# A change to a kernel

A Trainium2 kernel in raw Bass. Each change is traced through the code before it is run; then its result is given, and at the end why.

## The inputs

From the reference program:

~~~python
kernel_name = 'mk_recurrent_d2_jaxref_r8_0a98ec'
~~~

The reference program's inputs, by name, type and shape:

~~~text
L0_attn_x: float32 [4, 512, 256]
L0_attn_wq: float32 [256, 2048]
L0_attn_wk: float32 [256, 512]
L0_attn_wv: float32 [256, 64]
L0_attn_wo: float32 [256, 256]
L0_ffn_w_gate_up: float32 [2048, 256]
L0_ffn_w_proj: float32 [256, 1024]
L1_attn_Wq: float32 [256, 256]
L1_attn_bq: float32 [256]
L1_attn_Wk: float32 [256, 256]
L1_attn_bk: float32 [256]
L1_attn_Wv: float32 [256, 256]
L1_attn_bv: float32 [256]
L1_attn_Wo: float32 [256, 256]
L1_attn_bo: float32 [256]
L1_ffn_W0: float32 [1024, 256]
L1_ffn_bias0: float32 [1024]
L1_ffn_W1: float32 [256, 1024]
L1_ffn_bias1: float32 [256]
~~~

## The kernel

This version passes the check below. Parts that the changes do not touch are left out, as marked.

~~~python
import numpy as np
import concourse.bass as bass
from concourse import mybir
from contextlib import ExitStack
F32 = mybir.dt.float32
F32R = mybir.dt.float32r
BF16 = mybir.dt.bfloat16
F16 = mybir.dt.float16
ALU = mybir.AluOpType
ACT = mybir.ActivationFunctionType
AX = mybir.AxisListType
P = 128
B, SEQ, DIM = 4, 512, 256
TT = SEQ // P
DC = DIM // P
EPS = 1e-5
NH, NKV, DQK, DV = 16, 4, 128, 16
REP = NH // NKV
WIN, FRONT = 64, 32
SCALE0 = 1.0 / float(np.sqrt(np.float32(DQK)))
QT = 32
NT = P // QT
# ... lines 23 to 25 left out
SLOT = 32
DVE1 = DV + 1
HID = 1024
HC = HID // P
GS = 64
EPS_RMS = float(np.finfo(np.float32).eps)
HD = 16
GH = 4
NG = NH // GH
SCALE1 = 1.0 / float(np.sqrt(HD))
HALF = 4 * HD
# ... lines 37 to 45 stand in the diff
    def __init__(self, sem, per):
        self.sem, self.per = sem, per
    def at(self, b, count):
        return b * self.per + count
def misc_jobs(b):
    jobs = []
    for s in range(NKV * TT):
        jobs += [("rope", r) for r in rope_at(s)] + ffn_at(b, s) + ([("ot", 0)] if s == OT_UNIT else [])
        if b == 0 and s in TURN_UNITS:
# ... lines 55 to 61 stand in the diff
    front = [("xt", 0, c) for c in range(DC)] + [("rope", r) for r in range(5)]
    order = [(0, name) for name in front + [("v0",)]]
    for b in range(B):
        following = [(b + 1, name) for name in front] if b + 1 < B else []
# ... lines 66 to 72 stand in the diff
    for b, name in order:
        if name[0] in PLACED:
            bank[b, name] = PLACED[name[0]][name[-1] % len(PLACED[name[0]])]
            if name == ("xt", 0, 0):
                turn = 1
        elif name in LENT:
# ... lines 79 to 82 left out
    before, last = {}, {}
    for job in order:
        before[job] = last.get(bank[job])
        last[bank[job]] = job
# ... lines 87 to 104 left out
def build(nc, A, out):
    ctx = ExitStack()
    with ctx:
        def sb(name, shape, dt=F32):
            return ctx.enter_context(nc.sbuf_tensor(name, shape, dt))
        def sem(name):
            return ctx.enter_context(nc.semaphore(name))
        def sig(name, per):
            return Signal(sem(name), per)
# ... lines 114 to 117 left out
        wpT = sb("wpT", [P, HC, DIM])
        w1q_sb = sb("w1q_sb", [P, DC, DIM])
        w1k_sb = sb("w1k_sb", [P, DC, DIM])
        w1v_sb = sb("w1v_sb", [P, DC, DIM])
# ... lines 122 to 128 stand in the diff
        b1_bc = sb("b1_bc", [P, DIM])
        cos_sb = sb("cos_sb", [P, SEQ])
        sin_sb = sb("sin_sb", [P, SEQ])
# ... lines 132 to 137 left out
        X = sb("X", [P, 2, TT, DIM])
# ... lines 139 to 145 left out
        H = sb("H", [P, HC, SEQ])
        th = sb("th", [P, 2, SEQ])
        H16 = H[:, :, :].bitcast(F16)
# ... lines 149 to 153 left out
        Qp = sb("Qp", [P, NPAIR, SEQ], F32R)
        Kp = sb("Kp", [P, NPAIR, SEQ], F32R)
        mones = sb("mones", [P, P], F32R)
        mrow = (xnT_hi, xnT_lo)
        mx1 = sb("mx1", [P, 2, 4 * GH])
# ... lines 159 to 164 left out
        def cut(at, *dims):
            n = int(np.prod(dims))
            names = "abcd"[:len(dims)]
            v = region[:, at:at + n]
            if len(dims) == 1:
                return v
            return v.rearrange(f"p ({' '.join(names)}) -> p {' '.join(names)}",
                               **{c: d for c, d in zip(names, dims)})
# ... lines 173 to 181 left out
        sq = cut(SQ_AT, 2, SEQ)
        F = cut(SQ_AT, TT, DIM)
        TE0 = cut(KT_AT, TT, DIM)
        P1 = cut(0, 8, SEQ)
        Tn = cut(4096, 2, HD, GH * (S16 // 2))
# ... lines 187 to 192 stand in the diff
        WCOL = 2 * HID * DIM // P + DIM * HID // P
        PIECE = 1024
        NGU, NPIECE = 2 * HID * DIM // P // PIECE, WCOL // PIECE
        PG = PIECE // GS
        TERN_ORDER = [0, 2, 1, 3, 4, 5]
# ... lines 198 to 210 left out
        fraw = [x_slot1, w1_flat[:, 0:2 * PIECE].bitcast(F32), x_slot1, th[:, :, :].rearrange("p t n -> p (t n)")]
        N_F = 4
        def ffn1_parts(n):
# ... lines 214 to 220 stand in the diff
        at = {job: n for n, job in enumerate(order)}
# ... lines 222 to 232 stand in the diff
        L0T = NKV * TT
        t_full = sig("t_full", L0T + L1S)
        o_full = sig("o_full", NKV + NG)
        x_loaded = [sig(f"x_loaded{k}", 16) for k in range(2)]
        wrope_loaded = [sig(f"wrope_loaded{k}", 16 * NKV) for k in range(5)]
        spilled = [sig(f"spilled{j}", N_SPILL * 16) for j in range(2)]
        dealt = [sig(f"dealt{g}", N_DEAL * 16) for g in range(NG)]
# ... lines 240 to 246 left out
        fraw_loaded = [sem(f"fraw_loaded{n}") for n in range(N_F)]
# ... lines 248 to 277 left out
        sg_step = sig("sg_step", 2 * TT)
        bias_part = sig("bias_part", TT)
        biased = sig("biased", TT)
# ... lines 281 to 286 stand in the diff
        mx1_done = sig("mx1_done", 4 * NH)
        nm1_ready = sig("nm1_ready", NG)
        mrhi_ready = sig("mrhi_ready", NG)
        mrlo_ready = sig("mrlo_ready", NG)
        p1_ready = sig("p1_ready", 4 * NH)
        e_ready = sig("e_ready", TT)
# ... lines 293 to 298 left out
        f_part, f_part_pool = sem("f_part"), sem("f_part_pool")
        f_part_act = sem("f_part_act")
        N_TAB, N_W, N_W1 = 3, 9, 4
        def released(name):
            kind, n = name[0], name[-1]
            return {
# ... lines 305 to 308 left out
                "ot": lambda: [(ot_ready, n + 1)],
                "rope": lambda: [(swap_done, 2 * n + 2)],
                "gate": lambda: [(gate_done, n + 1)],
# ... lines 312 to 318 stand in the diff
                "down": lambda: [(e_ready, n + 1)],
                "wo1": lambda: [(sg_step, TT + n + 1)],
            }[kind]()
        def misc(b, name):
            return misc_bank[bank_of[b, name]]
        def misc_take(pe, b, name):
            if before[b, name]:
                b0, earlier = before[b, name]
                for signal, count in released(earlier):
                    pe.wait_ge(signal.sem, signal.at(b0, count))
        def misc_done(ins, name):
            ins.then_inc(misc_full, 1)
        def misc_wait(eng, b, name):
            eng.wait_ge(misc_full, at[b, name] + 1)
# ... lines 333 to 337 left out
        def grouped(ap):
            return ap.rearrange("p (g e) -> p g e", e=GS)
        def spread(ap):
# ... lines 341 to 355 stand in the diff
                if b == 1:
                    sp.wait_ge(f_part_pool, 3)
                if b >= 2:
                    sp.wait_ge(out_stored[b % 2].sem, out_stored[b % 2].at(b // 2, 0))
                sp.dma_start(X[:, b % 2], A["x"][b].rearrange("(t p) d -> p t d", p=P))\
                    .then_inc(x_loaded[b % 2].sem, 16)
            def load_wrope(b, r):
                if r >= 5:
                    sp.wait_ge(cos_done.sem, cos_done.at(b, r - 4))
                elif b:
                    sp.wait_ge(cos_done.sem, cos_done.at(b - 1, 5 * NKV + r - 4))
                sp.dma_start(wrope[:, r % 5], A["wrope"][r].rearrange("(c p) n -> p c n", p=P))\
                    .then_inc(wrope_loaded[r % 5].sem, 16)
            def spill(b, half):
                for which in range(2):
# ... lines 371 to 381 stand in the diff
                for part, done in enumerate((mrhi_ready, mrlo_ready)):
                    sp.wait_ge(done.sem, done.at(b, g + 1))
                    for par in range(2):
                        row = par * HALF + part
                        sp.dma_start(mrow[g % 2][row:row + 1, :, :].bitcast(F32)
                                     .rearrange("o h (t c) -> o (h t) c", c=P),
                                     mr[par * 8:par * 8 + 8, part, :].bitcast(F32)).then_inc(m_loaded[g % 2].sem, 16)
            def store_values(b):
                sp.wait_ge(v0_ready.sem, v0_ready.at(b, 1))
                sp.dma_start(v_rows.rearrange("(t p) n -> p t n", p=P), V0[:, :, :]).then_inc(v0_stored.sem, 16)
            def load_windows(b):
                sp.wait_ge(v0_stored.sem, v0_stored.at(b, 16))
                for k in range(SPAN // QT):
                    src = v_rows[WIN + k * QT:WIN + k * QT + NWIN * QT].rearrange("(n p) d -> p n d", p=QT)
                    sp.dma_start(VW[k * QT:(k + 1) * QT, :, :], src).then_inc(vw_loaded.sem, 16)
                front = v_rows[0:FRONT].unsqueeze(1).broadcast_to([FRONT, NWIN, NKV * DVE1])
                sp.dma_start(VW[SPAN:P, :, :], front).then_inc(vw_loaded.sem, 16)
            def store(b, t):
                sp.wait_ge(x2_ready.sem, x2_ready.at(b, t + 1))
                sp.dma_start(out[b, t * P:(t + 1) * P, :], X[:, b % 2, t, :])\
                    .then_inc(out_stored[b % 2].sem, 16)
            def load_piece(n):
                i, rows = TERN_ORDER[n], PIECE // DIM
                if n >= 4:
                    sp.wait_ge(tern_act, 3 * (0 if n == 4 else 2) + 1)
# ... lines 407 to 412 left out
            def load_ffn1(n):
                if n == 0:
                    sp.wait_ge(tern_act, 3 * 4 + 1)
                elif n == 1:
                    sp.wait_ge(tern_ready, NPIECE)
                elif n == 2:
                    sp.wait_ge(f_part, 2)
                else:
                    sp.wait_ge(h_ready.sem, h_ready.at(0, HC))
# ... lines 422 to 436 left out
            for b in range(B):
# ... lines 438 to 448 left out
                if b == 0:
                    for n in range(N_F):
                        load_ffn1(n)
                if 0 < b < B - 1:
                    load_x(b + 1)
                for r in range(5) if b + 1 < B else ():
# ... lines 455 to 462 stand in the diff
                    max_rows(b, g)
            for t in range(TT):
                store(B - 1, t)
            for k in range(2):
                sp.wait_ge(out_stored[k].sem, out_stored[k].at(B // 2, 0))
        @block.gpsimd
        def _(pool):
            def chunks(ap):
                return ap.rearrange("(c p) n -> p c n", p=P)
            def rotate(b, r):
                g, i = r // 5, r % 5
                dst = rotated(g, i)
# ... lines 475 to 482 left out
            def squares(b, i):
# ... lines 484 to 492 left out
                add = nc.gpsimd.tensor_tensor(sq[:, 1, :], sq[:, 1, :], sq[:, 0, :], ALU.add)
                add.then_inc((sq_ready if i == HC - 1 else sq_step).sem, 1)
            def split_ffn1(n, k):
                pool.wait_ge(f_part_act, 2 * N_F - 4 + 2 * k + n - 1)
                if k == 1:
                    pool.wait_ge(f_part_pool, n - 1)
                parts = ffn1_parts(n)
                nc.gpsimd.tensor_tensor((fraw[n], parts[:, 2, :])[k], fraw[n], parts[:, k, :], ALU.subtract)\
                    .then_inc(f_part_pool, 1)
            def add_bias(b, t):
                pool.wait_ge(g_ready.sem, g_ready.at(b, TT + t + 1))
                nc.gpsimd.tensor_tensor(F[:, t, :], TE1[:, t, :], bo_bc[:, :], ALU.mult).then_inc(bias_part.sem, 1)
# ... lines 505 to 538 left out
        def _(act):
# ... lines 540 to 559 left out
            def turned_weights(k):
# ... lines 561 to 563 left out
                if n < NGU:
                    dst = wguT[:, :, n * 512:(n + 1) * 512]
                    src = src.rearrange("p (c n) -> p c n", c=DC)
                else:
                    j = 2 * (n - NGU)
                    dst = wpT[:, 2 * j:2 * j + 4, :]
                    src = src.rearrange("p (c n) -> p c n", c=4)
                nc.scalar.activation(dst, src, ACT.Copy).then_inc(wt_freed.sem, 1)
            def split_ffn1(n, k):
# ... lines 573 to 578 left out
                elif k == 1:
                    act.wait_ge(f_part_pool, n - 1)
                nc.scalar.activation(ffn1_parts(n)[:, k, :], fraw[n], ACT.Copy).then_inc(f_part_act, 1)
            def xnT_half(b, h):
                misc_wait(act, b, ("xh", h))
                src = misc(b, ("xh", h))[:, :].rearrange("p (c n) -> p c n", c=DC)
                nc.scalar.activation(xnT[:, :, h * 256:(h + 1) * 256], src, ACT.Copy).then_inc(xnT_ready.sem, 1)
            def xnT_copies(b):
                for c in range(DC):
                    name = ("xt", 0, c)
                    misc_wait(act, b, name)
# ... lines 590 to 603 left out
            def key_windows(b, g):
                act.wait_ge(rope_done.sem, rope_done.at(b, 5 * g + 1))
                if g:
                    act.wait_ge(s_full.sem, s_full.at(b, TT * g))
# ... lines 608 to 613 left out
            def exps(b, u):
                for i in range(NT):
                    act.wait_ge(mx0_done.sem, mx0_done.at(b, NT * u + i + 1))
                    nc.scalar.activation(Sm[:, u % 2, i, :], Sm[:, u % 2, i, :], ACT.Exp,
                                         bias=nb0[:, u % 2, i:i + 1], scale=-1.0)\
                        .then_inc(p0_ready.sem, 1)
            def turned_outputs(b, c):
                misc_wait(act, b, ("ot", c))
                nc.scalar.activation(OT0[:, c, :], misc(b, ("ot", c))[:, :], ACT.Copy).then_inc(ot_ready.sem, 1)
            def half_tanh(b, i):
                misc_wait(act, b, ("gate", i))
# ... lines 625 to 628 left out
            def high_part(b, j):
                misc_wait(act, b, ("qk", j))
                src = misc(b, ("qk", j))[:, :]
                dst = stage[j // 2][:, j % 2, 0, :]
                if j % 2 == 0:
                    src = src.rearrange("p (q s) -> p q s", s=S16)
# ... lines 635 to 640 stand in the diff
                    swap(b, r)
            front(0)
            for b in range(B):
                if b == 0:
                    prepare(1)
                    act.wait_ge(w_loaded, 16 * N_W)
                    nc.scalar.activation(bo_bc[:, :], bo_bc[:, :], ACT.Copy, scale=0.5).then_inc(bo_halved, 1)
# ... lines 648 to 668 left out
                for t in range(TT):
                    act.wait_ge(f_ready.sem, f_ready.at(b, t + 1))
                    nc.scalar.activation(TE0[:, t, :], F[:, t, :], ACT.Tanh, scale=0.5)\
                        .then_inc(te_ready.sem, 1)
                xnT_half(b, 0)
                xnT_half(b, 1)
                if b == 0:
# ... lines 676 to 686 stand in the diff
                def max_high(g):
                    misc_wait(act, b, ("mt", g))
                    nc.scalar.activation(mr[:, 0, :], misc(b, ("mt", g))[0:4 * GH, 0:P], ACT.Copy)\
                        .then_inc(mrhi_ready.sem, 1)
                def half_tanh1(t):
                    act.wait_ge(e_ready.sem, e_ready.at(b, t + 1))
# ... lines 693 to 701 stand in the diff
                    for i in range(4 * GH):
                        n = 4 * GH * g + i
# ... lines 704 to 711 stand in the diff
                    front(b + 1)
        @block.tensor
        def _(pe):
            pe.wait_ge(ident_loaded, 16)
            def turn_weights(k):
# ... lines 717 to 719 left out
                dst = misc(0, ("wt", k))[:, :].bitcast(BF16)
                for j in range(8):
# ... lines 722 to 725 left out
                    mm = nc.tensor.transpose(dst[:, j * P:(j + 1) * P], tern_q[:, at_:at_ + P], identb[:, :])
                misc_done(mm, ("wt", k))
            def turn_rows(b):
                for c in range(DC):
                    name = ("xt", 0, c)
                    misc_take(pe, b, name)
                    for t in range(TT):
                        if c == 0:
                            pe.wait_ge(xn_ready.sem, xn_ready.at(b, t + 1))
                        mm = nc.tensor.transpose(misc(b, name)[:, t * P:(t + 1) * P],
                                                 xn[:, t, c * P:(c + 1) * P], ident[:, :])
                    misc_done(mm, name)
            def turn_half(b, h):
# ... lines 739 to 741 left out
                for c in range(DC):
                    for t in range(2):
                        mm = nc.tensor.transpose(misc(b, name)[:, c * 256 + t * P:c * 256 + (t + 1) * P],
                                                 xn[:, 2 * h + t, c * P:(c + 1) * P], ident[:, :])
                misc_done(mm, name)
            def product(b, name, lhs, width=SEQ):
                misc_take(pe, b, name)
                for c in range(DC):
                    mm = nc.tensor.matmul(misc(b, name)[:, 0:width], lhs(c), xnT[:, c, :],
# ... lines 751 to 756 left out
            def values0(b):
# ... lines 758 to 760 left out
                for t in range(TT):
                    for c in range(DC):
                        mm = nc.tensor.matmul(misc(b, name)[:, t * w:(t + 1) * w], xnT[:, c, t * P:(t + 1) * P],
                                              wv_sb[:, c, :], start=(c == 0), stop=(c == DC - 1))
                misc_done(mm, name)
            def scores0(b, u):
# ... lines 767 to 776 left out
                for i in range(NT):
                    q = qT[:, g % 2, t * NT + i, :, :].rearrange("p h q -> p (h q)")
                    keys = kW[:, (t - 1) * NT + i, :] if t else kT[:, g % 2, 0:P]
                    mm = nc.tensor.matmul(s_bank[u % 2][:, i * P:(i + 1) * P], q, keys, start=True, stop=True)
                mm.then_inc(s_full.sem, 1)
            def turn_probs0(b, u):
# ... lines 783 to 787 left out
                for i in range(NT):
                    mm = nc.tensor.transpose(t_bank[u % 2][:, i * P:(i + 1) * P], Sm[:, u % 2, i, :], ident[:, :])
                mm.then_inc(t_full.sem, 1)
            def attend0(b, u):
# ... lines 792 to 799 left out
                for i in range(NT):
                    values = VW[:, (t - 1) * NT + i, :] if t else V0[:, 0, :]
                    mm = nc.tensor.matmul(o_bank[i * SLOT:i * SLOT + DVE1, t * P:(t + 1) * P],
# ... lines 803 to 806 left out
            def turn_outputs0(b, c):
# ... lines 808 to 810 left out
                for t in range(TT):
                    mm = nc.tensor.transpose(misc(b, name)[:, t * P:(t + 1) * P], O_rows[:, t, c * P:(c + 1) * P],
# ... lines 813 to 828 left out
            for b in range(B):
                def ffn_job(kind, i):
                    name, col = (kind, i), (kind == "up") * HID + i * P
                    misc_take(pe, b, name)
                    for n, (part, c) in enumerate((part, c) for part in (xnT_hi, xnT_lo) for c in range(DC)):
                        mm = nc.tensor.matmul(misc(b, name)[:, :], wguT[:, c, col:col + P], part[:, c, :],
# ... lines 835 to 840 left out
                def projected(t, first=0, last=HC):
# ... lines 842 to 845 left out
                    for c in range(first, last):
                        mm = nc.tensor.matmul(misc(b, ("proj", t))[:, 0:DIM], H[:, c, t * P:(t + 1) * P],
# ... lines 848 to 872 left out
                for n in range(TT):
                    mm = nc.tensor.matmul(misc(b, ("proj", 0))[:, DIM + n:DIM + n + 1], sq[:, 1, n * P:(n + 1) * P],
                                          ones1[:, :], start=True, stop=True)
                misc_done(mm, ("proj", 0))
                def output0(t):
                    rows = slice(t * P, (t + 1) * P)
# ... lines 879 to 894 left out
                def qk_half(j, h):
# ... lines 896 to 899 left out
                    for c in range(DC):
                        mm = nc.tensor.matmul(misc(b, ("qk", j))[:, cols], w[:, c, (j // 2) * P:(j // 2 + 1) * P],
# ... lines 902 to 904 left out
                def values1(j, t):
# ... lines 906 to 908 left out
                    for c in range(DC):
                        mm = nc.tensor.matmul(misc(b, ("v1", j))[:, t * DIM:(t + 1) * DIM],
# ... lines 911 to 919 left out
                values1(0, 1)
                pe.wait_ge(xnT_ready.sem, xnT_ready.at(b, DC + 2))
                for j in range(4):
# ... lines 923 to 950 stand in the diff
                    if m % (4 * GH) == 0:
                        g = m // (4 * GH)
                        pe.wait_ge(dealt[g].sem, dealt[g].at(b, N_DEAL * 16))
                    scores1(m)
                    scores1(m + 1)
                def turn_max(g):
                    pe.wait_ge(nm1_ready.sem, nm1_ready.at(b, g + 1))
                    misc_take(pe, b, ("mt", g))
                    misc_done(nc.tensor.transpose(misc(b, ("mt", g))[0:4 * GH, 0:P], nm1[:, g % 2, :],
                                                  ident[:, :]), ("mt", g))
                def scores_turned(g, k, hp):
                    keys = slice(k * P, (k + 1) * P)
                    for par in range(2):
                        n = 4 * GH * g + GH * k + 2 * hp + par
                        if n >= WIDE_FROM + 6:
                            pe.wait_ge(p1_ready.sem, p1_ready.at(b, n - 5))
                        elif n >= WIDE_FROM + 3:
                            pe.wait_ge(mx1_done.sem, mx1_done.at(b, 4 * NH - 5 + n - WIDE_FROM))
# ... lines 969 to 975 stand in the diff
                    for par in range(2):
                        n = 4 * GH * g + GH * k + 2 * hp + par
                        rows = slice(par * HALF, (par + 1) * HALF)
                        nc.tensor.matmul(turned_bank(n)[:, :], mones[rows, :], mrow[g % 2][rows, hp, :],
                                         start=False, stop=True).then_inc(t_full.sem, 1)
                def attend1(g, k):
                    pe.wait_ge(p1_ready.sem, p1_ready.at(b, 4 * GH * g + GH * (k + 1)))
                    if k == 0:
                        pe.wait_ge(o_step.sem, o_step.at(b, 3 * (NKV + g - 1) + 1))
                    for h in range(GH):
                        n = 4 * GH * g + GH * k + h
                        mm = nc.tensor.matmul(o_bank[h * SLOT:h * SLOT + DVE1, :], V1[:, k, GH * g + h, :],
# ... lines 988 to 1020 stand in the diff
                        for hp in range(2):
                            n = 4 * GH * g + GH * k + 2 * hp
                            scores_turned(g, k, hp)
                            if n + LEAD < 4 * NH:
                                scores_ahead(n + LEAD)
# ... lines 1026 to 1035 left out
                for t in range(TT):
                    rows = slice(t * P, (t + 1) * P)
# ... lines 1038 to 1041 left out
        def _(dve):
            nc.vector.memset(mones[:, :].bitcast(F32), 0.0).then_inc(const_set, 1)
            dve.wait_ge(const_set, 1)
            for par in range(2):
                nc.vector.memset(mones[par * HALF:par * HALF + 2, :].bitcast(F32), 1.0).then_inc(const_set, 1)
# ... lines 1047 to 1049 left out
            nc.vector.memset(V1[:, :, :, HD:DVE1], 1.0).then_inc(const_set, 1)
            nc.vector.memset(o_bank[:, :], 0.0).then_inc(const_set, 1)
            def scales(n):
                i = TERN_ORDER[n]
                dve.wait_ge(tern_act, 3 * n + 3)
                nc.vector.tensor_reduce(tsum[i], grouped(tern_a[n % 2]), AX.X, ALU.add).then_inc(tern_scaled, 1)
                dve.wait_ge(tern_scaled, 3 * n + 1)
                nc.vector.tensor_scalar(tscl[i], tsum[i], 1.0 / GS, 1e-8, ALU.mult, ALU.max).then_inc(tern_scaled, 1)
                dve.wait_ge(tern_scaled, 3 * n + 2)
                nc.vector.tensor_scalar(tthr[i], tscl[i], 257.0 / 512.0, None, ALU.mult).then_inc(tern_scaled, 1)
# ... lines 1060 to 1075 left out
            def split_ffn1(n, k):
                parts = ffn1_parts(n)
                dve.wait_ge(f_part_act, 2 * n + k + 1)
# ... lines 1079 to 1127 left out
                    nc.vector.tensor_tensor(xnT_lo[:, c, :], misc(b, ("xt", 0, c))[:, :], xnT_hi[:, c, :],
                                            ALU.subtract).then_inc(xlo_ready.sem, 1)
# ... lines 1130 to 1210 left out
            for b in range(B):
# ... lines 1212 to 1235 left out
                def gated_ffn(t):
                    src = misc(b, ("proj", t))
                    misc_wait(dve, b, ("proj", t))
# ... lines 1239 to 1242 left out
                def gated_attention(t):
                    misc_wait(dve, b, ("wo0", t))
# ... lines 1245 to 1261 left out
                def half_rows(h):
                    cols = slice(h * 256, (h + 1) * 256)
                    dve.wait_ge(xnT_ready.sem, xnT_ready.at(b, DC + h + 1))
                    nc.vector.tensor_copy(x16[:, :, cols], xnT[:, :, cols]).then_inc(x16_ready.sem, 1)
                def values1(j):
                    misc_wait(dve, b, ("v1", j))
                    src = misc(b, ("v1", j))[:, :].rearrange("p (t h d) -> p t h d", t=2, d=HD)
                    bias = bv_bc[:, :].rearrange("p (h d) -> p h d", d=HD).unsqueeze(1)\
                        .broadcast_to([P, 2, NH, HD])
                    nc.vector.tensor_tensor(V1[:, 2 * j:2 * j + 2, :, 0:HD], src, bias, ALU.add)\
                        .then_inc(v1_ready.sem, 1)
                def low_part(j):
                    misc_wait(dve, b, ("qk", j))
                    dve.wait_ge(hi_ready.sem, hi_ready.at(b, j + 1))
                    src, (hi, lo) = misc(b, ("qk", j))[:, :], (stage[j // 2][:, j % 2, part, :] for part in range(2))
                    if j % 2 == 0:
                        src = src.rearrange("p (q s) -> p q s", s=S16)
                        hi = hi.rearrange("p (s q) -> p q s", s=S16)
                        lo = lo.rearrange("p (s q) -> p q s", s=S16)
                    nc.vector.scalar_tensor_tensor(out=lo, in0=src, scalar=bqk_sb[:, j:j + 1], in1=hi,
                                                   op0=ALU.add, op1=ALU.subtract)\
                        .then_inc(lo_ready.sem, 1)
# ... lines 1284 to 1298 stand in the diff
                    nc.vector.tensor_scalar(nm1[:, g % 2, :], mx1[:, g % 2, :], -1.0, None, ALU.mult)\
                        .then_inc(nm1_ready.sem, 1)
                def max_low(g):
                    misc_wait(dve, b, ("mt", g))
                    dve.wait_ge(mrhi_ready.sem, mrhi_ready.at(b, g + 1))
                    nc.vector.tensor_tensor(mr[:, 1, :], misc(b, ("mt", g))[0:4 * GH, 0:P], mr[:, 0, :],
                                            ALU.subtract).then_inc(mrlo_ready.sem, 1)
                def ffn_rows(t):
                    misc_wait(dve, b, ("down", t))
                    nc.vector.tensor_tensor(e16[:, t, 0:DIM], misc(b, ("down", t))[:, 0:DIM], b1_bc[:, :],
                                            ALU.add).then_inc(e_ready.sem, 1)
                for m in range(4 * NH):
                    maximum(m)
                    g, i = m // (4 * GH), m % (4 * GH)
                    if i == 15:
# ... lines 1314 to 1320 stand in the diff
                    if m in GATES:
                        t = GATES.index(m)
                        gate_of(b, 1, t, e16[:, t, 0:DIM])
# ... lines 1324 to 1333 left out
                def gated_output(t):
                    misc_wait(dve, b, ("wo1", t))
# ... lines 1336 to 1353 left out
def constants():
# ... lines 1355 to 1358 left out
    first = ((j <= i) & (j > i - WIN)) | ((j < FRONT) & (j <= i - WIN))
    first = np.tile(first.reshape(NT, 1, QT, P), (1, REP, 1, 1)).reshape(NT, P, P).transpose(1, 0, 2)
# ... lines 1361 to 1368 left out
def kernel(L0_attn_x, L0_attn_wq, L0_attn_wk, L0_attn_wv, L0_attn_wo, L0_ffn_w_gate_up, L0_ffn_w_proj,
# ... lines 1370 to 1374 left out
    def halves(w):
        return np.asarray(w).reshape(DIM, -1, DQK // 2, 2).transpose(1, 0, 3, 2).reshape(-1, DIM, DQK)
    rope_weights = np.concatenate([halves(L0_attn_wk)[:, None],
                                   halves(L0_attn_wq).reshape(NKV, REP, DIM, DQK)], axis=1)
    rope_weights = rope_weights.reshape(5 * NKV, DIM, DQK)
# ... lines 1380 to 1393 stand in the diff
    }
    nc = bacc.Bacc("TRN2", target_bir_lowering=False, num_devices=1)
    arrays, A = {}, {}
    for name, a in data.items():
        a = np.ascontiguousarray(a)
# ... lines 1399 to 1404 left out
~~~

## The check

Each version is built for the chip and then run in the instruction-level simulator with its race detector on. The run must end, and the outputs must be finite and agree with the reference within bounds. A version can fail by a data race, a semaphore race, a deadlock, NaN or inf, wrong values, a read of memory that it has not written, or a refusal by the build. The simulator fills memory that was never written with NaN and refuses most reads of bytes that still belong to an earlier tile.

## Change 1, to the kernel above

~~~diff
--- before.py
+++ after.py
@@ -37,9 +37,11 @@
 NPAIR = NH // 2
 LEAD = 4 * GH + 12
 WIDE_FROM = 4 * NH - LEAD
-N_SPILL, N_DEAL = 6, 8
-UP_FIRST, DOWN_FROM, DOWN_STEP = 8, 3, 9
-DEAL_GELU = 4
+N_SPILL, N_DEAL = 4, 8
+FIRST = 4 * GH
+ROWS = 2 * HD
+DEAL_GELU = 2
+FFN_ROWS, GATES = (19, 21, 23, 25), (24, 26, 29, 33)
 RSQRT = 13
 S16 = SEQ // 32
 class Signal:
@@ -55,7 +57,7 @@
             jobs += [("wt", 2 * TURN_UNITS.index(s) + k) for k in range(2)]
     jobs += [("proj", 0), ("proj", 1), ("ot", 1), ("wo0", 0), ("wo0", 1), ("proj", 2), ("proj", 3)]
     jobs += [("xh", 0), ("wo0", 2), ("wo0", 3), ("xh", 1), ("v1", 0)] + [("qk", j) for j in range(4)] + [("v1", 1)]
-    jobs += [("dup", i) for i in range(HC)] + [("down", 0), ("down", 1), ("mt", 0), ("down", 2), ("down", 3)]
+    jobs += [("dup", i) for i in range(HC)] + [("mt", 0)] + [("down", t) for t in range(TT)]
     jobs += [("mt", g) for g in range(1, NG)]
     return jobs
 def misc_order():
@@ -66,7 +68,7 @@
         order += [(b, name) for name in misc_jobs(b)] + following + [(b, ("wo1", t)) for t in range(TT)]
         order += [(b + 1, ("v0",))] if b + 1 < B else []
     return order
-PLACED = {"xt": (2, 0), "xh": (3, 0), "qk": (1, 2, 3, 4), "v1": (5, 6), "dup": (1, 2, 3, 4), "down": (3, 4, 1, 2), "mt": (2,)}
+PLACED = {"xt": (2, 0), "xh": (3, 0), "qk": (1, 2, 3, 4), "v1": (5, 6), "dup": (2, 2, 2, 2, 3, 4, 2, 3), "down": (4, 3, 4, 1), "mt": (2,)}
 LENT = {("rope", 1): 3, ("rope", 2): 4, ("proj", 2): 4, ("proj", 3): 5, ("wo0", 2): 0, ("wo0", 3): 6}
 def misc_banks(order):
     bank, turn = {}, 0
@@ -122,7 +124,7 @@
         wo1_sb = sb("wo1_sb", [P, 2, DIM])
         w0T = sb("w0T", [P, 3, DC, HID], BF16)
         w1T = sb("w1T", [P, 3, HC, DIM], BF16)
-        bqk_sb = sb("bqk_sb", [P, 4])
+        bqk_sb = sb("bqk_sb", [P, 7])
         b0_sb = sb("b0_sb", [P, HC])
         bv_bc = sb("bv_bc", [P, DIM])
         bo_bc = sb("bo_bc", [P, DIM])
@@ -187,6 +189,7 @@
         Y = cut(7680, 2, SEQ)
         x16 = cut(6144, SEQ).bitcast(F16).rearrange("p (c n) -> p c n", c=DC)
         TE1 = cut(10752, TT, DIM)
+        Q_first, K_first = cut(2048, SEQ), cut(2560, SEQ)
         e16 = F.bitcast(F16)
         mr = cut(6656, 2, P)[0:4 * GH].bitcast(F32R)
         stage = [cut(at_, 2, 2, SEQ).bitcast(F32R) for at_ in (7680, 0)]
@@ -214,7 +217,7 @@
             return (w0T, w1T)[n // 2][:, :, :, :].rearrange("p k a b -> p k (a b)")\
                 [:, :, (n % 2) * PIECE:(n % 2 + 1) * PIECE]
         v_rows = nc.dram_tensor("v_rows", (SEQ, NKV * DVE1), F32, kind="Internal").ap()
-        scratch = nc.dram_tensor("scratch", (2, 2, 2, 3, HD, GH, SEQ), F32, kind="Internal").ap()
+        scratch = nc.dram_tensor("scratch", (2, 3, 2, 2, 2, HD, 2, SEQ), F32, kind="Internal").ap()
         bank = [ctx.enter_context(nc.psum_tensor(f"bank{i}", [P, 512], F32)) for i in range(8)]
         s_bank, t_bank, o_bank, m_bank = bank[0:2], bank[2:4], bank[4], bank[5:8]
         order = misc_order()
@@ -222,11 +225,17 @@
         bank_of, before = misc_banks(order)
         misc_bank = m_bank + t_bank + s_bank
         s_ring, t_ring = s_bank + m_bank[0:1], t_bank + m_bank[1:2]
+        first_ring = s_bank + m_bank[0:2] + t_bank
+        def scores_bank(m):
+            return first_ring[m % 6] if m < FIRST else s_ring[(m - FIRST) % 3]
+        def scores_column(m):
+            i = m % (4 * GH)
+            hp, t = (i % GH // 2, i // GH) if m < FIRST else (i // 8, i // 2 % 4)
+            return i % 2 * 8 + hp * 4 + t
         def turned_bank(n):
             if n < WIDE_FROM:
                 return t_ring[n % 3]
-            k = (n - WIDE_FROM) % 6
-            return t_ring[k] if k < 3 else s_ring[(4 * NH - 6 + k) % 3]
+            return (t_ring + s_ring)[(n - WIDE_FROM) % 6]
         misc_full = sem("misc_full")
         L0S, L1S = NKV * TT, 4 * NH
         s_full = sig("s_full", L0S + L1S)
@@ -281,6 +290,7 @@
         bo_halved = sem("bo_halved")
         hi_ready = sig("hi_ready", 4)
         lo_ready = sig("lo_ready", 4)
+        qf_ready, kf_ready = sig("qf_ready", 1), sig("kf_ready", 1)
         x16_ready = sig("x16_ready", DC)
         v1_ready = sig("v1_ready", 2)
         gelu_done = sig("gelu_done", HC)
@@ -312,7 +322,7 @@
                 "up": lambda: [(h_ready, n + 1)],
                 "proj": lambda: [(f_ready, n + 1)],
                 "wo0": lambda: [(sg_step, n + 1)],
-                "qk": lambda: [(lo_ready, n + 1)],
+                "qk": lambda: [(lo_ready, n + 1)] + ([((qf_ready, kf_ready)[n], 1)] if n < 2 else []),
                 "v1": lambda: [(v1_ready, n + 1)],
                 "dup": lambda: [(gelu_done, n + 1)],
                 "mt": lambda: [(mrlo_ready, n + 1)],
@@ -341,15 +351,14 @@
             return ap.unsqueeze(2).broadcast_to([P, PG, GS])
         block = ctx.enter_context(nc.Block())
         def deal(eng, b, g, pars):
-            half, r0 = g // 2, (g % 2) * 2
+            half = g // 2
             eng.wait_ge(spilled[half].sem, spilled[half].at(b, N_SPILL * 16))
             for par in pars:
                 for dup in range(2):
                     rows = slice(par * HALF + dup * 2 * HD, par * HALF + (dup + 1) * 2 * HD)
-                    for dst, which, first in ((Qp, 0, 0), (Kp, 1, dup)):
-                        src = scratch[half, which, par, first:first + 2, :, r0:r0 + 2, :]
-                        eng.dma_start(dst[rows, 2 * g:2 * g + 2, :].bitcast(F32),
-                                      src.rearrange("k d r s -> (k d) (r s)")).then_inc(dealt[g].sem, 16)
+                    for dst, which in ((Qp, 0), (Kp, 1 + dup)):
+                        src = scratch[half, which, :, par, g % 2].rearrange("h d k s -> (d k) h s")
+                        eng.dma_start(dst[rows, 2 * g:2 * g + 2, :].bitcast(F32), src).then_inc(dealt[g].sem, 16)
         @block.sync
         def _(sp):
             def load_x(b):
@@ -371,11 +380,13 @@
                     j = 2 * half + which
                     sp.wait_ge(hi_ready.sem, hi_ready.at(b, j + 1))
                     sp.wait_ge(lo_ready.sem, lo_ready.at(b, j + 1))
-                    for par in range(2):
-                        src = stage[half][par * HALF:(par + 1) * HALF, which].bitcast(F32)
-                        sp.dma_start(scratch[half, which, par, 0:2].rearrange("k d r s -> (d r) k s"), src)                            .then_inc(spilled[half].sem, 16)
-                        if which:
-                            sp.dma_start(scratch[half, 1, par, 2].rearrange("d r s -> (d r) s"), src[:, 0, :])                                .then_inc(spilled[half].sem, 16)
+                    src = stage[half][:, which].bitcast(F32)
+                    rows = scratch[half, which].rearrange("h r g d k s -> (h r g d) k s")
+                    sp.dma_start(rows, src).then_inc(spilled[half].sem, 16)
+                    if which:
+                        rows = scratch[half, 2].rearrange("h r g d k s -> (h r g d) k s")
+                        for part in range(2):
+                            sp.dma_start(rows[:, part, :], src[:, 1 - part, :]).then_inc(spilled[half].sem, 16)
             def max_rows(b, g):
                 if g >= 2:
                     sp.wait_ge(t_full.sem, t_full.at(b, L0T + 4 * GH * (g - 1)))
@@ -455,8 +466,8 @@
                     load_wrope(b + 1, r)
                 for half in range(2):
                     spill(b, half)
-                    deal(sp, b, 2 * half, range(1) if half == 0 else range(2))
-                    deal(sp, b, 2 * half + 1, range(2))
+                    deal(sp, b, 1 + half, range(2) if half else range(1))
+                    deal(sp, b, 3 * half, range(2))
                 if b == 0:
                     load_x(1)
                 for g in range(NG):
@@ -635,6 +646,11 @@
                     dst = dst.rearrange("p (s q) -> p q s", s=S16)
                 nc.scalar.activation(dst, src, ACT.Identity, bias=bqk_sb[:, j:j + 1])\
                     .then_inc(hi_ready.sem, 1)
+            def first_queries(b):
+                src = misc(b, ("qk", 0))[:, :].rearrange("p (q s) -> p q s", s=S16)
+                dst = Q_first.rearrange("p (s q) -> p q s", s=S16)
+                nc.scalar.activation(dst, src, ACT.Identity, bias=bqk_sb[:, 5:6], scale=bqk_sb[:, 4:5])\
+                    .then_inc(qf_ready.sem, 1)
             def front(b):
                 xnT_copies(b)
                 for r in range(5):
@@ -676,11 +692,13 @@
                     split_ffn1(2, 0)
                 for j in range(4):
                     high_part(b, j)
+                    if j == 1:
+                        first_queries(b)
                 for n, k in ((3, 0), (2, 1), (3, 1)) if b == 0 else ():
                     split_ffn1(n, k)
                 for i in range(HC):
                     if i == DEAL_GELU:
-                        deal(act, b, 0, range(1, 2))
+                        deal(act, b, 1, range(1, 2))
                     misc_wait(act, b, ("dup", i))
                     nc.scalar.activation(H16[:, i, 0:SEQ], misc(b, ("dup", i))[:, :], ACT.Gelu,
                                          bias=b0_sb[:, i:i + 1]).then_inc(gelu_done.sem, 1)
@@ -693,9 +711,8 @@
                     nc.scalar.activation(TE1[:, t, :], e16[:, t, 0:DIM], ACT.Tanh, scale=0.5)\
                         .then_inc(te_ready.sem, 1)
                 nc.scalar.activation(warm[:, :], ones1[:, :], ACT.Exp)
-                half_tanh1(0)
                 max_high(0)
-                for t in range(1, TT - 1):
+                for t in range(TT):
                     half_tanh1(t)
                 act.wait_ge(spilled[1].sem, spilled[1].at(b, N_SPILL * 16))
                 for g in range(NG):
@@ -704,8 +721,6 @@
                         act.wait_ge(t_full.sem, t_full.at(b, L0T + n + 1))
                         nc.scalar.activation(P1[:, n % 8, :], turned_bank(n)[:, :], ACT.Exp, scale=SCALE1)\
                             .then_inc(p1_ready.sem, 1)
-                        if n == 3:
-                            half_tanh1(TT - 1)
                         if i == 5 and g + 1 < NG:
                             max_high(g + 1)
                 if b + 1 < B:
@@ -923,28 +938,44 @@
                     qk_half(j, 1)
                 values1(1, 0)
                 values1(1, 1)
-                pe.wait_ge(x16_ready.sem, x16_ready.at(b, DC))
                 if b == 0:
                     pe.wait_ge(f_part, 4)
                     pe.wait_ge(f_part_act, 4)
                 def up1_job(i):
                     name = ("dup", i)
                     misc_take(pe, b, name)
+                    if i == 0:
+                        pe.wait_ge(x16_ready.sem, x16_ready.at(b, DC))
+                    elif i == 4:
+                        pe.wait_ge(mx1_done.sem, mx1_done.at(b, 11))
+                    elif i == 5:
+                        pe.wait_ge(mx1_done.sem, mx1_done.at(b, 12))
                     for n, (k, c) in enumerate((k, c) for k in range(3) for c in range(DC)):
                         mm = nc.tensor.matmul(misc(b, name)[:, :], w0T[:, k, c, i * P:(i + 1) * P],
                                               x16[:, c, :], start=(n == 0), stop=(n == 3 * DC - 1))
                     misc_done(mm, name)
-                def scores1(m):
-                    g, i = m // (4 * GH), m % (4 * GH)
-                    hp, t, par = i // 8, i // 2 % 4, i % 2
-                    if m >= 3:
-                        pe.wait_ge(mx1_done.sem, mx1_done.at(b, m - 2))
+                def scores_first(m):
+                    h, t = m % GH, m // GH
+                    if m >= 6:
+                        pe.wait_ge(mx1_done.sem, mx1_done.at(b, m - 5))
+                    elif m >= 3:
+                        pe.wait_ge(lo_ready.sem, lo_ready.at(b, (1, 3, 4)[m - 3]))
                     elif m == 2:
                         pe.wait_ge(xnT_ready.sem, xnT_ready.at(b, 2 * DC))
                     else:
                         pe.wait_ge(v1_ready.sem, v1_ready.at(b, m + 1))
+                    if m == 0:
+                        pe.wait_ge(qf_ready.sem, qf_ready.at(b, 1))
+                        pe.wait_ge(kf_ready.sem, kf_ready.at(b, 1))
+                    rows = slice(h * ROWS, (h + 1) * ROWS)
+                    nc.tensor.matmul(scores_bank(m)[:, :], Q_first[rows, t * P:(t + 1) * P], K_first[rows, :],
+                                     start=True, stop=True).then_inc(s_full.sem, 1)
+                def scores1(m):
+                    g, i = m // (4 * GH), m % (4 * GH)
+                    hp, t, par = i // 8, i // 2 % 4, i % 2
+                    pe.wait_ge(mx1_done.sem, mx1_done.at(b, m - 2 if m >= FIRST + 3 else m - 3))
                     rows = slice(par * HALF, (par + 1) * HALF)
-                    nc.tensor.matmul(s_ring[m % 3][:, :], Qp[rows, 2 * g + hp, t * P:(t + 1) * P],
+                    nc.tensor.matmul(scores_bank(m)[:, :], Qp[rows, 2 * g + hp, t * P:(t + 1) * P],
                                      Kp[rows, 2 * g + hp, :], start=True, stop=True)\
                         .then_inc(s_full.sem, 1)
                 def scores_ahead(m):
@@ -969,7 +1000,7 @@
                         elif n >= 3:
                             pe.wait_ge(p1_ready.sem, p1_ready.at(b, n - 2))
                         else:
-                            pe.wait_ge(e_ready.sem, e_ready.at(b, n + 1))
+                            pe.wait_ge(e_ready.sem, e_ready.at(b, n + 2))
                         rows = slice(par * HALF, (par + 1) * HALF)
                         nc.tensor.matmul(turned_bank(n)[:, :], Kp[rows, 2 * g + hp, keys], Qp[rows, 2 * g + hp, :],
                                          start=True, stop=False)
@@ -988,33 +1019,36 @@
                                               P1[:, n % 8, :], start=(k == 0), stop=(k == TT - 1))
                     if k == TT - 1:
                         mm.then_inc(o_full.sem, 1)
-                def down(first, last):
-                    for m in range(first, min(last, TT * 3 * HC)):
-                        t, n = m // (3 * HC), m % (3 * HC)
-                        name = ("down", t)
-                        if n == 0:
-                            misc_take(pe, b, name)
-                        mm = nc.tensor.matmul(misc(b, name)[:, 0:DIM], H16[:, n % HC, t * P:(t + 1) * P],
-                                              w1T[:, n // HC, n % HC, :],
-                                              start=(n == 0), stop=(n == 3 * HC - 1))
-                        if n == 3 * HC - 1:
-                            misc_done(mm, name)
-                for i in range(UP_FIRST):
-                    up1_job(i)
-                for m in range(0, LEAD, 2):
-                    if m == 4 * GH + 2:
-                        turn_max(0)
-                    scores_ahead(m)
-                    if UP_FIRST + m // 2 < HC:
-                        up1_job(UP_FIRST + m // 2)
-                    if m // 2 == DOWN_FROM:
-                        pe.wait_ge(gelu_done.sem, gelu_done.at(b, HC))
-                        if b == 0:
-                            pe.wait_ge(f_part_pool, 4)
-                            pe.wait_ge(f_part_act, 2 * N_F)
-                    n = DOWN_STEP * (m // 2 - DOWN_FROM)
-                    down(max(n, 0), n + DOWN_STEP)
-                pe.wait_ge(v1_ready.sem, v1_ready.at(b, 2))
+                def down(t):
+                    name = ("down", t)
+                    misc_take(pe, b, name)
+                    if t == TT - 1:
+                        pe.wait_ge(mx1_done.sem, mx1_done.at(b, FIRST))
+                    for n in range(3 * HC):
+                        i, part = n // 3, n % 3
+                        if t == 0 and part == 0:
+                            pe.wait_ge(gelu_done.sem, gelu_done.at(b, i + 1))
+                        mm = nc.tensor.matmul(misc(b, name)[:, 0:DIM], H16[:, i, t * P:(t + 1) * P],
+                                              w1T[:, part, i, :], start=(n == 0), stop=(n == 3 * HC - 1))
+                    misc_done(mm, name)
+                for t in range(TT):
+                    for h in range(GH):
+                        scores_first(GH * t + h)
+                    up1_job(t)
+                up1_job(4)
+                up1_job(5)
+                scores_ahead(FIRST)
+                up1_job(6)
+                scores_ahead(FIRST + 2)
+                up1_job(7)
+                turn_max(0)
+                if b == 0:
+                    pe.wait_ge(f_part_pool, 4)
+                    pe.wait_ge(f_part_act, 2 * N_F)
+                for t in range(TT):
+                    down(t)
+                    scores_ahead(FIRST + 4 + 2 * t)
+                pe.wait_ge(dealt[0].sem, dealt[0].at(b, N_DEAL * 16))
                 for g in range(NG):
                     pe.wait_ge(m_loaded[g % 2].sem, m_loaded[g % 2].at(b, 64 * (g // 2) + 64))
                     for k in range(TT):
@@ -1284,15 +1318,19 @@
                 half_rows(0)
                 values1(0)
                 half_rows(1)
+                def first_keys():
+                    nc.vector.tensor_scalar(K_first, misc(b, ("qk", 1))[:, :], bqk_sb[:, 4:5], bqk_sb[:, 6:7],
+                                            ALU.mult, ALU.add).then_inc(kf_ready.sem, 1)
                 for j in range(4):
                     low_part(j)
+                    if j == 1:
+                        first_keys()
                 values1(1)
-                FFN_ROWS, GATES = (12, 17, 22, 27), (16, 21, 26, 35)
                 def maximum(m):
                     g, i = m // (4 * GH), m % (4 * GH)
-                    column = i % 2 * 8 + i // 2
+                    column = scores_column(m)
                     dve.wait_ge(s_full.sem, s_full.at(b, L0S + m + 1))
-                    nc.vector.tensor_reduce(mx1[:, g % 2, column:column + 1], s_ring[m % 3][:, :], AX.X, ALU.max)\
+                    nc.vector.tensor_reduce(mx1[:, g % 2, column:column + 1], scores_bank(m)[:, :], AX.X, ALU.max)\
                         .then_inc(mx1_done.sem, 1)
                 def negate_max(g):
                     dve.wait_ge(mx1_done.sem, mx1_done.at(b, 4 * GH * (g + 1)))
@@ -1314,7 +1352,7 @@
                         negate_max(g)
                     if i == 15 and g >= 2:
                         outputs1(b, g - 2)
-                    if i == 2 and g:
+                    if m == FIRST + 5 or i == 2 and g >= 2:
                         max_low(g - 1)
                     if m in FFN_ROWS:
                         ffn_rows(FFN_ROWS.index(m))
@@ -1380,14 +1418,16 @@
     wo1 = np.asarray(L1_attn_Wo).reshape(2, S16 // 2, NG, GH, DIM).transpose(0, 3, 2, 1, 4)
     def dealt(v):
         v = np.asarray(v)
-        return np.moveaxis(v.reshape(*v.shape[:-1], 2, GH, 2, HD), -3, -1).reshape(v.shape)
+        return np.swapaxes(v.reshape(*v.shape[:-1], 2, 2, GH, HD), -3, -2).reshape(v.shape)
     bq, bk = (dealt(v).reshape(2, P) for v in (L1_attn_bq, L1_attn_bk))
+    own = np.arange(P) // HD % 2 == 0
     data = {
         "x": L0_attn_x, "wrope": rope_weights, "wv": L0_attn_wv,
         "wo0": L0_attn_wo, "wgu": L0_ffn_w_gate_up, "wp": L0_ffn_w_proj,
         "w1q": dealt(L1_attn_Wq), "w1k": dealt(L1_attn_Wk), "w1v": L1_attn_Wv, "wo1": wo1.reshape(DIM, DIM),
         "w0T": np.asarray(L1_ffn_W0).T, "w1T": np.asarray(L1_ffn_W1).T,
-        "bqk": np.stack([bq[0], bk[0], bq[1], bk[1]], axis=1),
+        "bqk": np.stack([bq[0], bk[0], bq[1], bk[1], own, np.where(own, bq[0], 0), np.where(own, bk[0], 0)],
+                        axis=1).astype(np.float32),
         "b0": np.asarray(L1_ffn_bias0).reshape(HC, P).T,
         "bv": L1_attn_bv, "bo": L1_attn_bo, "b1": L1_ffn_bias1,
         "identb": np.eye(P, dtype=ml_dtypes.bfloat16), **constants(),
~~~

### Trace

1. The diff in order.
 - Constants: `N_SPILL` 6→4, `FIRST`=16, `ROWS`=32, `DEAL_GELU`=2, and new `FFN_ROWS` and `GATES`.
 - Job list: `mt 0` goes before all `down`. `PLACED` gives new banks to `dup` and `down`.
 - `bqk_sb` grows to 7 columns. `Q_first` and `K_first` take region columns 2048..3071. `scratch` is reshaped.
 - `first_ring`, `scores_bank` and `turned_bank` remap PSUM; `scores_column` picks the column of `mx1`.
 - New signals `qf_ready` and `kf_ready`; the `qk` release is extended.
 - `deal`, `spill` and the SP and ACT deal order change.
 - ACT gains `first_queries`, and the `half_tanh1` order moves.
 - PE gains `scores_first`, and `up1_job`, `scores1` and `down` are reordered.
 - DVE gains `first_keys`, with new columns and a new `max_low` place.
 - The host changes `dealt` and `bqk`.

2. Do the DMA counts match? For `which`=0 there is one DMA; for `which`=1 there is one plus two. The total per half is 4, which equals `N_SPILL`. A deal of one g makes 2 pars × 2 dups × 2 = 8, which equals `N_DEAL`. SP deals g=1 par 0, then g=0, then g=2 and g=3; ACT deals g=1 par 1. Each g therefore reaches 128, and every wait is for the full count. The Trainium skill on DMA says only the full count means that all data landed, so sharing `dealt[1]` between two queues is sound.

3. Does the new layout put the right heads in the right rows? The host now gives row p = h4·32 + g·16 + d for head 8·half + 4g + h4. The scratch axes `h r g d` (2,2,2,16) split that p with h4 = 2h + r. `scratch[half, which, :, par, g % 2]` leaves (h,d,k,s), and `(d k)` merges because 1024 = 2·512. The result is [32, 2, 512], the shape of `dst[rows, 2 * g:2 * g + 2, :]`, with head 4g + 2hp + par. Q rows are (hi,lo) in both dups; K is (hi,lo) in dup 0 and (lo,hi) in dup 1 through `src[:, 1 - part, :]`. The four products hh, ll, hl, lh result.

4. Are the first score operands right? `own` is one where g=0. Thus row block h·32 holds 16 real rows of head h and 16 zeros. `Q_first` = src·own + masked bq[0], stored in the same `(s q)` permutation as the high part; `K_first` matches with bk[0] and no permutation. Row starts are 0, 32, 64, 96, which the Trainium skill on TensorE names as legal tile positions. Both operands are fp32. A VectorE input from PSUM with SBUF pointer scalars is legal, as is a pointer scale on ScalarE.

5. Who else owns columns 2048..3071? `stage[1]` ends at 2047 and x16 starts at 6144. P1 slots 4 and 5 cover these bytes; ACT writes them only after `t_full` for n=4 and n=5, which PE signals after every `scores_first`. The full region map is left out, but this batch's earlier PE reads precede the qk `misc_full` that both writers await.

6. Bank walk for the first sixteen. `first_ring` = banks 0,1,5,6,2,3.
 - m=0 and m=1 follow v1_ready 1 and 2 (v1 in banks 0 and 1). m=2 (bank 5) waits xnT_ready 4, after xh 1.
 - m=3 (bank 6, qk 0) waits lo_ready 1, and m=0 has already waited qf_ready. m=4 (bank 2) waits lo_ready 3; m=5 (bank 3) waits lo_ready 4.
 - m=6 waits mx1_done 1; m=15 waits 10, so m=9 in bank 6 is read.
 - Consecutive m fall in different banks, and from m=6 on each waits for the maximum of m-6, the last in its bank, so no two row tiles share one at once.

7. `dup` and `down`: dup 0..3 and 6 sit in bank 7, dup 4 and 7 in bank 2, dup 5 in bank 3. dup 0 follows qk 1, released by lo_ready 2 and kf_ready. dup 4 waits mx1_done 11, covering m=10 in bank 2; dup 5 waits 12, covering m=11 in bank 3. down 0 (bank 3) follows gelu 6, down 1 (bank 2) gelu 8, down 2 (bank 3) e_ready 1. down 3 (bank 6) adds mx1_done 16, covering m=15.

8. Later scores: m=16,17,18 go to banks 0,1,5 and wait 13,14,15, covering m=12,13,14. m=19 waits 17. For the turned scores, n=0 (bank 2, down 1) waits e_ready 2, n=1 (bank 3, down 2) waits 3, n=2 (bank 6, down 3) waits 4. At n=39 the new map gives `s_ring[0]`; its last score is m=61, since 45 % 3 = 0, and the wait is 62. n=40 and n=41 wait 63 and 64 for m=62 and 63. n=42 waits p1_ready 37. The banks of n=58, 59 and 63 shift; waits of the next batch on them lie partly in omitted lines.

9. Can the queues lock? DVE after m=15 negates group 0. PE turns it after dup 7, ACT takes the high part before any `half_tanh1`, and DVE takes the low part at m=21, whose scores precede down 1. ffn_rows 0 at m=19 needs down 0, and down 2 needs that e_ready. ffn_rows 3 at m=25 needs down 3, issued after scores 25. Gates at 24, 26, 29, 33 need tanhs 0..3, all before the exps. Scores 28 follow scores_turned(0,0,0), which needs e_ready 2 and 3. Nothing circles.

10. Removed waits: the first groups skip `dealt[0]`, restored by the explicit wait before the g loop; `scores_ahead(16)` waits dealt[1]. The later v1_ready 2 wait is covered by m=1. x16_ready moves to dup 0. The f_part waits remain, and gelu waits for i=0..7 occur in down 0.

11. Columns: for m<16, i%2·8 + hp·4 + t with h = m%4 and t = m//4; all sixteen are filled once. For later m, hp·4 + t = i//2, the old value.

12. Is a read-read bank overlap open? `first_queries` reads bank 6 on ACT after `high_part(1)`, while DVE `low_part(0)` reads bank 6 after hi_ready 1. No printed wait orders these two. The Trainium skill on PSUM says two engines reading one bank and quadrant together collide on the chip. Neither read changes bytes, and the later writer waits for both lo_ready and qf_ready. The printed check does not establish that read-read overlap is refused; this stays as a risk.

13. Forecast: counts, layouts, bank reuse and queue order all close. The riskiest access is the unordered pair of reads of bank 6; for writes, the line that closes it is the qk release with `qf_ready`, matched by the wait at m=0. Passing is the likelier outcome, with a bank conflict the chief alternative.

Verdict before the run: it passes the check (chance of passing: 69 in 100).

### Result

The version failed with a data race.

~~~text
PsumBankConflict: PSUM bank conflict (core 0): Activation READ(bank6) and the earlier DVE READ(bank6) both use PSUM bank 6, partitions 0-31, and nothing orders them: the earlier instruction is DVE instruction #355 and engine Activation is only synchronized with DVE instructions through #351.
Prior Instruction I-8438 : DVE TensorScalarPtr wait:S[hi_ready]>=1 out=[dt.float32r@region_set+8192:[[12800, 128], [1, 32], [32, 16]]] in=[dt.float32@bank6_set:[[512, 128], [1, 512]], dt.float32@bqk_sb_set:[[7, 128], [1, 1]], dt.float32r@region_set+7680:[[12800, 128], [1, 32], [32, 16]]] op0=AluOpType.add reverse0=False op1=AluOpType.subtract reverse1=False apply_transpose=False is_tensor_scalar_addr=False is_scalar_tensor_tensor=True is_tensor_tensor_scan=False negate_second_output=False  update:S[lo_ready]++1
Current Instruction I-1577 : ACT Activation out=[dt.float32@region_set+2048:[[12800, 128], [1, 32], [32, 16]]] in=[dt.float32@bank6_set:[[512, 128], [1, 512]], dt.float32@bqk_sb_set+5:[[7, 128], [1, 1]], dt.float32@bqk_sb_set+4:[[7, 128], [1, 1]], 0] func=ActivationFunctionType.Identity  update:S[qf_ready]++1
~~~

## Trying a fix

Step 12 found it: DVE #355, waiting `hi_ready`>=1, is `low_part(0)`, and I-1577, updating `qf_ready`, is `first_queries`; ACT knows DVE only through #351. A repair must order these bank 6 reads. Waiting in `first_queries` for `lo_ready` 1 suffices; `first_keys` already follows `hi_ready` 2.

~~~diff
--- before.py
+++ after.py
@@ -648,4 +648,5 @@
                     .then_inc(hi_ready.sem, 1)
             def first_queries(b):
+                act.wait_ge(lo_ready.sem, lo_ready.at(b, 1))
                 src = misc(b, ("qk", 0))[:, :].rearrange("p (q s) -> p q s", s=S16)
                 dst = Q_first.rearrange("p (s q) -> p q s", s=S16)
~~~

The `lo_ready` increment belongs to DVE #355, so the ACT read now follows it. No cycle shows: `low_part(0)` needs only `hi_ready` 1, already issued, and DVE's printed predecessors need earlier ACT work. The count is per batch. Remaining risks are hidden: the older owners of columns 2048 to 3071 and the next batch's waits on the remapped turned banks, both partly in left-out lines. Chance of passing: 77 in 100.

The patched version passed the check.

The patched version passed, so the run confirms that the wait orders the two reads and closes no circle; it was not run on a chip. The patch cures the fault. ACT gives up running `first_queries`, and the high parts queued behind it, before `low_part(0)` ends; `first_keys` keeps its place. The worries about columns 2048 to 3071 and the next batch's waits rested partly on left-out lines; the check reported nothing there.

## Why change 1 failed

The rule is the run's own, and the Trainium skill's PSUM page agrees: two engines in one bank and quadrant collide, reads against reads included, and colliding readers mostly get wrong data. By that page a chip would go wrong whenever the two overlap in time (not run). Before the change, qk 0 had only its high-part and low-part reads, ordered by `hi_ready`.

The trace in hindsight. Step 12 found the exact pair, "No printed wait orders these two", and then set it aside: "The printed check does not establish that read-read overlap is refused". That was the false step. The check fails a version for a data race, and the run reported this bank conflict as one.

Its comfort, "Neither read changes bytes", also misses the point: colliding readers can return wrong data although no byte changes, so the later writer's waits on `lo_ready` and `qf_ready` were no answer.

Step 13 kept the pair as the riskiest access but still called passing the likelier outcome. An unordered pair of two engines in one bank should have carried the verdict, since nothing else in the queues supplies the missing order. The bank arithmetic of steps 6 to 8 holds. The patched version needed no change to it, only the missing wait.

To carry over. When a change adds a read of a PSUM bank, look for a wait that orders it against every access by another engine to the same 32-partition quadrants of that bank, reads as well as writes. There, two reads by ScalarE and VectorE conflict too.
